# A change to a kernel

A Trainium2 kernel in raw Bass. Each change is traced through the code before it is run; then its result is given, and at the end why.

## The inputs

The reference program's inputs, by name, type and shape:

~~~text
x: float32 [16, 128, 512]
ctx_1024: float32 [16, 128, 256]
fside_BxSx2_0: float32 [16, 128, 2]
L0_attn_W_Q: float32 [16, 512, 128]
L0_attn_b_Q: float32 [16, 128]
L0_attn_W_K: float32 [16, 512, 128]
L0_attn_b_K: float32 [16, 128]
L0_attn_W_V: float32 [16, 512, 128]
L0_attn_b_V: float32 [16, 128]
L0_attn_W_O: float32 [16, 128, 512]
L0_attn_b_O: float32 [512]
L0_xattn_Wq: float32 [512, 512]
L0_xattn_Wkv: float32 [256, 1024]
L0_xattn_Wout: float32 [512, 512]
L0_xattn_bout: float32 [512]
L0_ffn_router_w: float32 [32, 512]
L0_ffn_e_bias: float32 [32]
L0_ffn_W_gate: float32 [32, 512, 256]
L0_ffn_W_up: float32 [32, 512, 256]
L0_ffn_W_down: float32 [32, 256, 512]
L0_ffn_shared_gate: float32 [512, 512]
L0_ffn_shared_up: float32 [512, 512]
L0_ffn_shared_down: float32 [512, 512]
L1_attn_weight_qkv: float32 [1536, 512]
L1_attn_weight_out: float32 [512, 512]
L1_xattn_Wq: float32 [512, 2048]
L1_xattn_Wk: float32 [256, 2048]
L1_xattn_Wv: float32 [256, 2048]
L1_xattn_Wo: float32 [2048, 512]
L1_xattn_gq: float32 [128]
L1_xattn_gk: float32 [128]
L1_ffn_gate_w: float32 [8, 512]
L1_ffn_gate_proj: float32 [8, 352, 512]
L1_ffn_up_proj: float32 [8, 352, 512]
L1_ffn_down_proj: float32 [8, 512, 352]
~~~

## The kernel

This version passes the check below. Parts that the changes do not touch are left out, as marked.

~~~python
from contextlib import ExitStack
import numpy as np
import concourse.bass as bass
from concourse import mybir
from concourse.alu_op_type import AluOpType
F32 = mybir.dt.float32
F32R = mybir.dt.float32r
I32 = mybir.dt.int32
U32 = mybir.dt.uint32
ALU = mybir.AluOpType
ACT = mybir.ActivationFunctionType
AX = mybir.AxisListType
P = 128
D = 512
C = D // P
B = 16
# ... lines 17 to 19 left out
def done(n):
    return n + 1 + LEAD
def landed(n):
    return 16 * (n + 1)
class Stage:
    def __init__(self, nc, ctx, name):
        self.nc, self.ctx, self.name, self.used = nc, ctx, name, []
        ctx.callback(self.clear)
# ... lines 28 to 31 left out
    def sbuf(self, name, shape, dt=F32):
        return self.ctx.enter_context(self.nc.sbuf_tensor(f"{self.name}_{name}", shape, dt))
    def sem(self, name):
        self.used.append(self.nc.alloc_semaphore(f"{self.name}_{name}"))
        return self.used[-1]
    def sems(self, *names):
        return [self.sem(n) for n in names]
def head_start(engine, *sems):
    for s in sems:
        engine.sem_inc(s, LEAD)
def carry_wait(engine, still):
    engine.memset(still[:], 0.0)
def heads(ap, n):
    return ap.rearrange("p (h d) -> p h d", h=n)
def split_product(nc, ps, a_hi, a_lo, b_hi, b_lo, start=True, stop=True):
# ... lines 47 to 53 stand in the diff
    QK = "qk" if rope else "kq"
    with ExitStack() as ctx:
        st = Stage(nc, ctx, name)
        pQ, pK, pV, pA, pB, pS, pP, pO = psum
        rows_of = {"q": C, "k": KC, "v": KC, "o": H}
        raw, raw_in = staged.tile, staged.parts
# ... lines 60 to 62 left out
        xin = st.sbuf("xin", [P, D])
        xall = st.sbuf("xall", [P, B, D])
# ... lines 65 to 108 left out
        c_in, x_in, y_in, ctx_in, b_in, out_st = st.sems("c_in", "x_in", "y_in", "ctx_in", "b_in", "out_st")
        w_hi = {n: st.sem(f"hi_{n}") for n in KINDS}
        w_lo = {n: st.sem(f"lo_{n}") for n in KINDS}
        pe_x, pe_q, pe_k, pe_v = st.sems("pe_x", "pe_q", "pe_k", "pe_v")
        pe_qt, pe_kt, pe_s, pe_pt, pe_z, pe_o = st.sems("pe_qt", "pe_kt", "pe_s", "pe_pt", "pe_z", "pe_o")
# ... lines 114 to 116 left out
        v_tq, v_tk, v_q, v_k, v_v = st.sems("v_tq", "v_tk", "v_q", "v_k", "v_v")
# ... lines 118 to 145 left out
        def is_batch(b, n):
            return isinstance(b, int) and b == n
        @block.sync
        def _(sp):
            def weights(n, g):
# ... lines 151 to 154 left out
                part = w[:, H * g:H * g + H] if n == "o" else w[:, :, D * g:D * g + D]
                sp.dma_start(raw[:, RAW[n], 0:rows_of[n], :], part).then_inc(raw_in[RAW[n]], 16)
            def context(u, b):
                if rms:
                    sp.wait_ge(g_lo, done(u - 1))
                    sp.dma_start(src[:], w_dram["ctxT"][:, b]).then_inc(ctx_in, 16)
            def biases(g):
                if rope:
                    for n in "qkv":
                        sp.dma_start(bias[n][:], w_dram["b" + n][D * g:D * g + D].partition_broadcast(P)).then_inc(b_in, 16)
            def slot(g, b, par, first=False, last=False):
                u = B * g + b
                if g == 0 and before_last(b):
                    sp.wait_ge(pe_x, done(b + 1))
                    sp.dma_start(xin[:], x_src[b + 2]).then_inc(x_in, 16)
                if first:
                    weights("o", 0)
                    sp.dma_start(yall[:], x_src.rearrange("b p d -> p b d")).then_inc(y_in, 16)
# ... lines 173 to 176 left out
                if is_batch(b, 1) and g < G - 1:
                    for n in "qkv":
                        weights(n, g + 1)
                if ends(b) and g < G - 1:
                    if rope:
                        sp.wait_ge(v_v, done(u))
                    biases(g + 1)
                    weights("o", g + 1)
                if background and g >= G - 2:
                    background(sp, u - B * (G - 2))
# ... lines 187 to 192 stand in the diff
            def store(b):
# ... lines 194 to 204 stand in the diff
            store(B - 1)
            if keep is None:
                sp.wait_ge(out_st, 16 * B)
        @block.scalar
        def _(act):
            head_start(act, act_x, act_qt, act_kt, act_e, act_z, act_pt, act_hi)
            if rope:
                for n in tab:
                    act.dma_start(tab[n][:], w_dram[n]).then_inc(c_in, 16)
                act.dma_start(bo[:], w_dram["bo"].partition_broadcast(P)).then_inc(c_in, 16)
            else:
                act.dma_start(g2[:, 0, :], w_dram["gq"].partition_broadcast(P)).then_inc(c_in, 16)
                act.dma_start(g2[:, 1, :], w_dram["gk"].partition_broadcast(P)).then_inc(c_in, 16)
            def take_x(b):
                act.wait_ge(pe_x, done(b))
                nc.scalar.copy(xall[:, b, :], pP[:, :]).then_inc(act_x, 1)
            def source(g, b, par):
# ... lines 222 to 226 left out
                if rms:
                    act.wait_ge(ctx_in, landed(u))
                    copy = nc.scalar.copy(s_hi[:, par], src[:])
                copy.then_inc(act_hi, 1)
            def take_z(u):
                act.wait_ge(pe_z, done(u))
                act.wait_ge(pe_o, done(u - 1))
# ... lines 234 to 275 left out
        def _(pool):
# ... lines 277 to 280 left out
            def source(g, b, par):
# ... lines 282 to 350 left out
        def _(dve):
# ... lines 352 to 456 left out
            dve.wait_ge(c_in, 16 * n_const)
            if rms:
# ... lines 459 to 463 left out
            add_output(G - 1, B - 1)
            normed(B - 1)
        @block.tensor
# ... lines 467 to 475 stand in the diff
                    pe.wait_ge(w_lo[n], rows_of[n] * g + c + 1)
            def project(n, ps, a_hi, a_lo, g, b, par, sem):
                for c in range(rows_of[n]):
# ... lines 479 to 481 left out
                step.then_inc(sem, 1)
# ... lines 483 to 488 left out
            def turn_q(u):
                pe.wait_ge(v_q if rope else v_tq, done(u))
# ... lines 491 to 494 left out
            def turn_k(u):
                pe.wait_ge(v_k, done(u))
# ... lines 497 to 550 left out
            project("v", pV, s_hi, s_lo, 0, 0, 0, pe_v)
            turn_q(0)
            turn_k(0)
            each_unit(pe, slot)
# ... lines 555 to 561 stand in the diff
    W = 32
    NBLK = NH * W // P
    ROUNDS = NBLK // 4
    HB = NH // 2
    KC = C if causal else w_dram["ctxT"].shape[2]
    SCALE = float(1.0 / np.sqrt(float(DH)))
    LAG = plan["lag"]
    SUBS = W // DH
    with ExitStack() as ctx:
        st = Stage(nc, ctx, name)
        pS = banks[:, 0:2, :]
        pJ, pT, pP, pO, pZ0, pZ1 = (banks[:, n, :] for n in range(2, 8))
# ... lines 574 to 579 left out
        xin = st.sbuf("xin", [P, D])
# ... lines 581 to 588 left out
        ones = st.sbuf("ones", [P, SUBS, W])
# ... lines 590 to 621 left out
        c_in, x_in, r_in, ctx_in, out_st = st.sems("c_in", "x_in", "r_in", "ctx_in", "out_st")
        w_hi, w_lo = ({n: st.sem(f"{s}_{n}") for n in KINDS} for s in ("hi", "lo"))
        w_in = staged.w_in
        act_sh, g_sl, v_xl, zl = st.sems("act_sh", "g_sl", "v_xl", "zl")
        pe_x, pe_q, pe_k, pe_v, pe_t, pe_s, pe_pt, pe_z0, pe_z1, pe_o = st.sems(
            "pe_x", "pe_q", "pe_k", "pe_v", "pe_t", "pe_s", "pe_pt", "pe_z0", "pe_z1", "pe_o")
        act_x, act_v, act_t, act_e, act_pt, act_zt, act_tab = st.sems("act_x", "act_v", "act_t", "act_e", "act_pt", "act_zt", "act_tab")
        v_q, v_k, v_sm, v_nm, v_low, v_r0, v_r1, v_z0, v_z1, v_y, v_st, v_mv, v_yn, v_tab = st.sems(
# ... lines 630 to 637 left out
        def each_batch(engine, slot):
# ... lines 639 to 646 left out
            with engine.Fori(0, B // 2 - 2) as i:
# ... lines 648 to 650 left out
            for b in (B - 2, B - 1):
                for s in range(UN):
                    slot(b, s, b % 2, ahead=b < B - 1)
# ... lines 654 to 660 stand in the diff
                sp.dma_start(src[:], w_dram["ctxT"][:, 0]).then_inc(ctx_in, 16)
            if "o" not in staged.raw:
# ... lines 663 to 669 stand in the diff
                    sp.dma_start(src[:], w_dram["ctxT"][:, b + 1]).then_inc(ctx_in, 16)
            def store(b):
                if keep is None:
                    sp.wait_ge(v_yn, done(b))
                    sp.dma_start(x_dst(b), yn[:]).then_inc(out_st, 16)
            def next_residual(b):
                sp.wait_ge(v_y, done(b))
                sp.dma_start(xres[:], x_src(b + 1)).then_inc(r_in, 16)
# ... lines 678 to 691 left out
            if keep is None:
                sp.wait_ge(out_st, landed(B))
        @block.scalar
        def _(act):
# ... lines 696 to 698 left out
            if rope:
                act.dma_start(pos[:], w_dram["pos"]).then_inc(c_in, 16)
                act.dma_start(freq[:], w_dram["freq"]).then_inc(c_in, 16)
# ... lines 702 to 786 left out
        def _(pool):
# ... lines 788 to 799 left out
            def rotated(b, t):
# ... lines 801 to 803 left out
                nc.gpsimd.tensor_tensor(o[:, :, 0:DH], heads(tc[t][:], NH), heads(ts[t][:], NH), ALU.add).then_inc(g_sem, 1)
# ... lines 805 to 808 left out
            def take_z_lo(b):
                pool.wait_ge(act_zt, done(b))
                nc.gpsimd.tensor_tensor(z_lo[:], zn[:], z_hi[:].bitcast(F32), ALU.subtract).then_inc(zl, 1)
# ... lines 812 to 814 left out
            def residual(b):
                if rope:
                    pool.wait_ge(r_in, landed(b))
# ... lines 818 to 823 left out
            def slot(b, s, par, back=True, ahead=True, older=True):
                if causal and s % 2:
# ... lines 826 to 830 left out
                for e in plan["pool"][s]:
                    if e == "c" and ahead:
                        context_lo(b + 1)
                    if e in ("q", "k") and ahead and rope:
# ... lines 835 to 842 stand in the diff
            context_lo(0)
            split_lo("v")
            if rope:
# ... lines 846 to 987 left out
        @block.tensor
        def _(pe):
            head_start(pe, pe_x, pe_q, pe_k, pe_v, pe_t, pe_s, pe_pt, pe_z0, pe_z1, pe_o)
# ... lines 991 to 1000 stand in the diff
                for i in range(first, behind):
                    c, k = divmod(i, 3)
                    a = (a_lo, a_hi, a_hi)[k][:, c, :]
                    w = (hi[n], lo[n], hi[n])[k][:, c, :]
                    last = nc.tensor.matmul(ps[:, :], a, w, start=i == 0, stop=i == 3 * rows_of[n] - 1)
                if behind == 3 * rows_of[n]:
                    last.then_inc(sem, 1)
            def project_q(b, parts):
                if parts[0] == 0:
                    pe.wait_ge(v_xl, done(b))
                project("q", pJ, x_hi, x_lo, pe_q, parts)
# ... lines 1012 to 1031 left out
            def place(s, j):
                r, block_ = s % 4, 4 * (s // 4) + j
                return 4 * block_ + r, slice(W * r, W * r + W), block_
# ... lines 1035 to 1131 left out
PLAN_8 = {
    "lag": 3,
    "pe": [
        ["x", "s", "p", ("o2", 8, 12)],
        ["p", ("q", 0, 3), "pv"],
        ["s", "rp", "p", ("q", 3, 9)],
        ["p", ("q", 9, 12), "pv", "rx"],
        ["s", "p", ("k", 0, 3), "rl", ("k", 3, 6)],
        ["p", ("v", 0, 3), "pv", ("v", 3, 6), 0],
        ["s", "p", ("o", 0, 2), 1, ("o", 2, 4), 2],
        ["p", ("o", 4, 6), 3, ("o", 6, 8), "pv"],
# ... lines 1143 to 1159 stand in the diff
class Chain:
    def __init__(self, engine, sem):
        self.engine, self.sem, self.n = engine, sem, 0
    def __call__(self, ins):
        self.n += 1
        ins.then_inc(self.sem, 1)
        self.engine.wait_ge(self.sem, self.n)
def in_turns(engine, slot, rounds, ring, rest=0):
    slot(0, 0, back=False)
    with engine.Fori(0, rounds - 1) as i:
# ... lines 1170 to 1174 left out
    for n in range(rest):
        slot(rounds, n, ahead=n < rest - 1)
def following(i, n, ring):
# ... lines 1178 to 1183 stand in the diff
        self.parts = [st.sem(f"{name}_in{n}") for n in range(3)]
    def fetch(self, engine, n, source):
        rows = source.shape[1]
        engine.dma_start(self.tile[:, n, 0:rows], source).then_inc(self.parts[n], 16)
class StagedNarrow:
    def __init__(self, st, tile, name, w_dram):
        short = w_dram["wk"].shape[1] < C
        self.w_dram = w_dram
        places = {"q": tile[:, 0], "k": tile[:, 1, 0:2], "v": tile[:, 1, 2:4], "o": tile[:, 2]}
        self.raw = places if short else {n: tile[:, i] for i, n in enumerate("qkv")}
        self.w_in = {n: st.sem(f"{name}_in_{n}") for n in "qkvo"}
    def fetch(self, engine, n):
        engine.dma_start(self.raw[n], self.w_dram["w" + n]).then_inc(self.w_in[n], 16)
class SharedExpert:
    def __init__(self, nc, st, psum, ident, xall, staged, base, first, count):
        self.nc, self.ident, self.xall, self.base, self.first = nc, ident, xall, base, first
        self.COUNT = count
        self.pX, self.pG, self.pU, self.pO = psum[0:4]
        self.wg, self.wu, self.wd = (staged.tile[:, n] for n in range(3))
        self.wg_in, self.wu_in, self.wd_in = staged.parts
        self.xT = st.sbuf("sxT", [P, 2, C, P])
        self.gate = st.sbuf("gate", [P, C, P])
        self.h = self.gate
        self.pe_x, self.pe_g, self.pe_u, self.pe_o = st.sems("pe_x", "pe_g", "pe_u", "pe_o")
        self.act_x, self.act_g, self.v_h, self.v_b = st.sems("act_x", "act_g", "v_h", "v_b")
    def scalar(self, act):
        nc = self.nc
        head_start(act, self.act_x, self.act_g)
        for k in range(-1, self.COUNT):
            if k >= 0:
                act.wait_ge(self.pe_g, done(k))
                act.wait_ge(self.pe_o, done(k - 1))
# ... lines 1216 to 1269 left out
class CappedRouter:
    NE, K, NG, CAP, DROPPED = 32, 4, 8, 80, 80 * 32
    PAIRS = B // 2
    CHOSEN, PLACED = 23, 7
    def __init__(self, nc, st, tri, ones, ident, xall, w_dram, packed, ready):
        self.nc, self.tri, self.ones, self.ident, self.xall, self.w_dram = nc, tri, ones, ident, xall, w_dram
        self.packed, self.ready = packed, ready
        NE, K, NG = self.NE, self.K, self.NG
        self.rw = st.sbuf("rw", [P, C, NE])
        self.iota = st.sbuf("iota", [P, P])
        self.bias = st.sbuf("bias", [P, NE])
        self.limit = st.sbuf("limit", [P, NE])
        self.xT = st.sbuf("rxT", [P, C, P])
        self.es, self.den = st.sbuf("es", [P, 2, NE]), st.sbuf("den", [P, 2, NE])
        self.score = st.sbuf("score", [P, B, NE])
        self.biased, self.masked = st.sbuf("biased", [P, 2, NE]), st.sbuf("masked", [P, 2, NE])
        self.larger, self.sums = st.sbuf("larger", [P, 2 * NG, 2]), st.sbuf("sums", [P, 2 * NG, 2])
        self.two, self.either = st.sbuf("two", [P, 2 * NG]), st.sbuf("either", [P, 2 * NG])
        self.gscore, self.gmask = st.sbuf("gscore", [P, 2, NG]), st.sbuf("gmask", [P, 2, NG])
        self.gtop, self.gtopi, self.gtopf = st.sbuf("gtop", [P, 2, 8]), st.sbuf("gtopi", [P, 2, 8], U32), st.sbuf("gtopf", [P, 2, 8])
        self.geq = st.sbuf("geq", [P, 2, 3, NG])
        self.top, self.topi, self.topf = st.sbuf("top", [P, 2, 8]), st.sbuf("topi", [P, 2, 8], U32), st.sbuf("topf", [P, B, 8])
        self.hot, self.sel = st.sbuf("hot", [P, 2, K, NE]), st.sbuf("sel", [P, 2, NE])
        self.carry, self.pos, self.over = st.sbuf("carry", [P, NE]), st.sbuf("pos", [P, 2, NE]), st.sbuf("over", [P, 2, NE])
        self.prod, self.rowf = st.sbuf("prod", [P, 2, K, NE]), st.sbuf("rowf", [P, 2, K])
        self.rows = st.sbuf("rows", [P, B, K], U32)
        self.c_in, self.pe_x, self.pe_l, self.pe_c, self.act_x, self.act_s, self.v_c, self.v_r, self.v_p, self.sent = st.sems(
            "c_in", "pe_x", "pe_l", "pe_c", "act_x", "act_s", "v_c", "v_r", "v_p", "sent")
# ... lines 1298 to 1316 left out
    def count(self, pe, p, bank):
        NE = self.NE
        pe.wait_ge(self.v_r, self.chosen(p, 23))
        first, second = self.sel[:, 0], self.sel[:, 1]
# ... lines 1321 to 1342 left out
        vec, v_r, NE = self.nc.vector, self.v_r, self.NE
# ... lines 1344 to 1360 left out
        vec, v_r, NE, NG = self.nc.vector, self.v_r, self.NE, self.NG
# ... lines 1362 to 1377 left out
    def by_expert(self, dve, p):
        vec, v_r, NE, K = self.nc.vector, self.v_r, self.NE, self.K
# ... lines 1380 to 1393 left out
    def place(self, dve, p, bank):
        vec, v_p, NE, K = self.nc.vector, self.v_p, self.NE, self.K
        each = [P, 2, NE]
        dve.wait_ge(self.pe_c, done(p))
        vec.tensor_tensor(self.pos[:], bank[:, 2 * NE:4 * NE].rearrange("p (b e) -> p b e", b=2),
                          self.carry[:].unsqueeze(1).to_broadcast(each), ALU.add).then_inc(v_p, 1)
        dve.wait_ge(v_p, self.placed(p, 1))
        vec.tensor_tensor(self.carry[:], bank[:, 4 * NE:5 * NE], self.carry[:], ALU.add).then_inc(v_p, 1)
        vec.tensor_tensor(self.over[:], self.pos[:], self.limit[:].unsqueeze(1).to_broadcast(each), ALU.is_ge).then_inc(v_p, 1)
        dve.wait_ge(v_p, self.placed(p, 3))
        vec.scalar_tensor_tensor(out=self.pos[:], in0=self.over[:], scalar=2.0 * self.DROPPED, in1=self.pos[:],
                                 op0=ALU.mult, op1=ALU.add).then_inc(v_p, 1)
        dve.wait_ge(v_p, self.placed(p, 4))
        vec.tensor_tensor(self.prod[:], self.hot[:], self.pos[:].unsqueeze(2).to_broadcast([P, 2, K, NE]), ALU.mult).then_inc(v_p, 1)
        dve.wait_ge(v_p, self.placed(p, 5))
        vec.tensor_reduce(self.rowf[:], self.prod[:], AX.X, ALU.add).then_inc(v_p, 1)
        dve.wait_ge(v_p, self.placed(p, 6))
        vec.tensor_scalar(self.rows[:, 2 * p:2 * p + 2], self.rowf[:], float(self.DROPPED), None, ALU.min).then_inc(v_p, 1)
    def send(self, pool, p, n):
        if n == 0:
            if p == 0:
                for s, value in self.ready:
                    pool.wait_ge(s, value)
            pool.wait_ge(self.v_p, self.placed(p, 7))
        b, k = 2 * p + n // self.K, n % self.K
        self.nc.gpsimd.indirect_dma_start(self.packed, bass.IndirectOffsetOnAxis(ap=self.rows[:, b, k:k + 1], axis=0),
                                          self.xall[:, b, :], None, bounds_check=self.NE * self.CAP - 1,
                                          oob_is_err=False).then_inc(self.sent, 16)
    def weigh(self, dve, v, weight, hot, prod, wt, wsum):
        vec, NE, K = self.nc.vector, self.NE, self.K
        step = Chain(dve, v)
# ... lines 1425 to 1434 left out
def late_routing(nc, name, psum, router, weight, shared, prefetch):
    LAST = router.PAIRS - 1
    with ExitStack() as ctx:
        st = Stage(nc, ctx, name)
        pX, pC = psum[4:6], psum[6]
        part = shared(st)
        hot, prod = (part.base[:, b].rearrange("p (b e) -> p b e", b=B) for b in (B - 2, B - 1))
        wt, wsum = st.sbuf("wt", [P, B, router.K]), st.sbuf("wsum", [P, B])
        v_w = st.sem("v_w")
        block = ctx.enter_context(nc.Block())
        @block.sync
        def _(sp):
# ... lines 1447 to 1452 stand in the diff
            pool.wait_ge(router.sent, 16 * router.K * B)
        @block.scalar
        def _(act):
# ... lines 1456 to 1459 left out
            part.scalar(act)
# ... lines 1461 to 1477 left out
        def _(pe):
# ... lines 1479 to 1482 left out
            router.count(pe, LAST - 1, pC)
            part.begin(pe)
            pe.wait_ge(router.v_p, router.placed(LAST - 1, 2))
            router.count(pe, LAST, pC)
# ... lines 1487 to 1493 stand in the diff
        pX, pL, pC = psum[0:2], psum[2:4], psum[4:6]
        rw = st.sbuf("rw", [P, C, NE])
        iota = st.sbuf("iota", [P, P])
# ... lines 1497 to 1499 left out
        hot = st.sbuf("hot", [P, K, B, NE])
# ... lines 1501 to 1509 left out
        npair, first = st.sbuf("npair", [P, NE]), st.sbuf("first", [P, NE + 1])
        past, before = st.sbuf("past", [P, NP, NE]), st.sbuf("before", [P, NP, NE])
        texp, tsum = st.sbuf("texp", [P, NP]), st.sbuf("tsum", [P, NP])
        c_in, pe_x, pe_l, pe_c, act_x, act_e, v_l, v_sel, v_c, v_p, v, sent, tabled = st.sems(
            "c_in", "pe_x", "pe_l", "pe_c", "act_x", "act_e", "v_l", "v_sel", "v_c", "v_p", "v", "sent", "tabled")
        block = ctx.enter_context(nc.Block())
        @block.sync
        def _(sp):
            sp.dma_start(rw[:], w_dram["rw"]).then_inc(c_in, 16)
            sp.dma_start(iota[:], w_dram["iota"]).then_inc(c_in, 16)
# ... lines 1520 to 1525 stand in the diff
                pool.wait_ge(v_p, g + 1)
                for b in range(b0, b0 + size):
                    for k in range(K):
                        nc.gpsimd.indirect_dma_start(packed, bass.IndirectOffsetOnAxis(ap=target[:, b, k:k + 1], axis=0), xall[:, b, :],
                                                     None, bounds_check=NE * REGION - 1, oob_is_err=False).then_inc(sent, 16)
            pool.wait_ge(sent, 16 * K * B)
        @block.scalar
        def _(act):
            head_start(act, act_x)
            for b in range(B):
                act.wait_ge(pe_x, done(b))
# ... lines 1537 to 1541 left out
        def _(dve):
            vec = nc.vector
            step = Chain(dve, v)
            dve.wait_ge(c_in, 32)
# ... lines 1546 to 1564 left out
            def place(g):
                b0, size = GROUPS[g]
                own = slice(b0, b0 + size)
                dve.wait_ge(pe_c, g + 1)
                for n in range(size):
                    step(vec.tensor_tensor(carry[:, b0 + n + 1], carry[:, b0 + n], pC[g % 2][:, P + NE * n:P + NE * n + NE], ALU.add))
                step(vec.tensor_tensor(pos[:, own], pC[g % 2][:, 0:NE * size].rearrange("p (b e) -> p b e", b=size), carry[:, own], ALU.add))
                step(vec.tensor_tensor(prod[:, :, own], hot[:, :, own], pos[:, own].unsqueeze(1).to_broadcast([P, K, size, NE]), ALU.mult))
                step(vec.tensor_reduce(rowf[:, own].rearrange("p b k -> p k b"), prod[:, :, own], AX.X, ALU.add))
                vec.tensor_copy(target[:, own], rowf[:, own]).then_inc(v_p, 1)
# ... lines 1575 to 1605 left out
        def _(pe):
            head_start(pe, pe_x, pe_l)
            def turn_x(b):
# ... lines 1609 to 1611 left out
                last.then_inc(pe_x, 1)
# ... lines 1613 to 1621 left out
            def count(g):
# ... lines 1623 to 1627 left out
                nc.tensor.matmul(pC[g % 2][:, 0:NE * size], tri[:], own, start=True, stop=True)
                nc.tensor.matmul(pC[g % 2][:, P:P + NE * size], ones[:], own, start=True, stop=True).then_inc(pe_c, 1)
            turn_x(0)
            pe.wait_ge(c_in, 32)
            for b in range(B):
                if b + 1 < B:
# ... lines 1634 to 1640 stand in the diff
    NE, F, R = 32, 256, 8
    def __init__(self, st, w_dram):
        self.w_dram = w_dram
        self.wg = st.sbuf("wg", [P, self.R, C, self.F])
        self.wu = st.sbuf("wu", [P, self.R, C, self.F])
        self.wd = st.sbuf("wd", [P, self.R, self.F // P, D])
        self.w_in = [st.sem(f"w_in{n}") for n in range(self.R)]
    def load(self, sp, e, n):
        for t, name in ((self.wg, "wg"), (self.wu, "wu"), (self.wd, "wd")):
            sp.dma_start(t[:, n], self.w_dram[name][e]).then_inc(self.w_in[n], 16)
# ... lines 1651 to 1657 stand in the diff
        st = Stage(nc, ctx, "m")
        pX, pG, pU, pO = psum[0:2], psum[2:4], psum[4:6], psum[6:8]
        wg, wu, wd, w_in = weights.wg, weights.wu, weights.wd, weights.w_in
# ... lines 1661 to 1667 stand in the diff
            "z_out", "pe_x", "pe_g", "pe_u", "pe_o", "act_g", "act_y", "v_x", "v_h")
        block = ctx.enter_context(nc.Block())
        @block.sync
        def _(sp):
            def load(i, n):
                sp.dma_start(xe[:, n, :], packed[R * i + n]).then_inc(x_in[n], 16)
                if not (isinstance(i, int) and i == 0):
                    weights.load(sp, R * i + n, n)
            def store(i, n):
                sp.wait_ge(act_y, done(R * i + n))
                sp.dma_start(result[0:NE * CAP].rearrange("(e r) d -> e r d", r=CAP)[R * i + n], ye[:, n % 2, :]).then_inc(y_out[n % 2], 16)
            for n in range(2):
                sp.sem_inc(y_out[n], 16)
            for n in range(R):
                load(0, n)
            sp.dma_start(result[NE * CAP:NE * CAP + 1, :], zero[0:1, :]).then_inc(z_out, 16)
            with sp.Fori(0, NE // R - 1) as i:
                for n in range(R):
                    sp.wait_ge(pe_o, done(R * i + n))
# ... lines 1687 to 1691 left out
            for n in range(2):
                sp.wait_ge(y_out[n], landed(NE // 2))
# ... lines 1694 to 1728 left out
        def _(pe):
# ... lines 1730 to 1735 left out
            def up(ps, w, n, sem):
# ... lines 1737 to 1740 left out
                last.then_inc(sem, 1)
            def down(i, n):
# ... lines 1743 to 1747 left out
                last.then_inc(pe_o, 1)
# ... lines 1749 to 1763 left out
class RoutedWeights:
    NE, F, FC = 8, 352, 3
    def __init__(self, st, w_dram, expert, tile):
        self.w_dram, self.expert, self.tile = w_dram, expert, tile
# ... lines 1768 to 1775 stand in the diff
        sp.dma_start(self.raw["g"][:, w], self.w_dram["wg"][e]).then_inc(self.gate_in[w], 16)
        sp.dma_start(self.raw["u"][:, w], self.w_dram["wu"][e]).then_inc(self.up_in[w], 16)
        for part, name in zip(self.each_down(self.raw["d"], w), ("wd01", "wd2")):
            sp.dma_start(part, self.w_dram[name][e]).then_inc(self.d_in[w], 16)
def routed_experts(nc, psum, ident, packed, result, weights, NP):
    F, FC, R = weights.F, weights.FC, 4
    NT = 2 * NP
    ROUNDS, REST = NT // R, NT % R
    LAST = (ROUNDS, REST - 1) if REST else (ROUNDS - 1, R - 1)
    rows = [P, P, F - 2 * P]
# ... lines 1786 to 1792 stand in the diff
        x_hi, x_lo = (st.sbuf(n, [P, 2, C, P], F32R) for n in ("x_hi", "x_lo"))
        gate = st.sbuf("gate", [P, 2, F])
# ... lines 1795 to 1801 stand in the diff
            "pe_x", "pe_g", "pe_u", "pe_h", "pe_o", "act_x", "act_g", "act_h", "v_x", "v_y", "v_h", "v_hl")
        block = ctx.enter_context(nc.Block())
        def later(i, n):
# ... lines 1805 to 1832 stand in the diff
            for w in range(REST // 2):
                refill(ROUNDS - 1, w)
            for n in range(REST, R):
# ... lines 1836 to 1838 left out
            for n in range(R):
                sp.wait_ge(y_out[n], landed(ROUNDS + (n < REST)))
        @block.scalar
        def _(act):
            head_start(act, act_x, act_g, act_h, act_gate, act_d)
            def take_x(i, n):
                act.wait_ge(pe_x, done(R * i + n))
                act.wait_ge(pe_u, done(R * i + n - 2))
                nc.scalar.copy(x_hi[:, n % 2], pX[:, :]).then_inc(act_x, 1)
            def take_h(i, n):
                act.wait_ge(pe_h, done(R * i + n))
                act.wait_ge(pe_o, done(R * i + n - 2))
                nc.scalar.copy(h_hi[:, n % 2, 0:2], pH[:, 0:2 * P])
                nc.scalar.copy(h_hi[0:rows[2], n % 2, 2], pH[0:rows[2], 2 * P:3 * P]).then_inc(act_h, 1)
            def split_gate(i, w):
                act.wait_ge(gate_in[w], landed(i))
                act.wait_ge(pe_g, done(R * i + 2 * w - 3))
                nc.scalar.copy(hi["g"][:, w], raw["g"][:, w]).then_inc(act_gate, 1)
            def split_d(i, w):
                act.wait_ge(d_in[w], 32 * (i + 1))
                act.wait_ge(pe_o, done(R * i + 2 * w - 3))
                first, second = zip(each_down(hi["d"], w), each_down(raw["d"], w))
# ... lines 1861 to 1994 left out
def combine(nc, name, base, result, rows, weight, x_dst, K, shared=None, ahead=None):
    R = 4
    with ExitStack() as ctx:
        st = Stage(nc, ctx, name)
        got = st.sbuf("got", [P, R, K, D])
        acc = st.sbuf("acc", [P, R, D])
# ... lines 2001 to 2007 left out
        g_in, y_out = ([st.sem(f"{s}{n}") for n in range(R)] for s in ("g_in", "y_out"))
        g_c, g_ve, g_rs, v_k, v_acc, v_st, v_mv, v_yn = st.sems("g_c", "g_ve", "g_rs", "v_k", "v_acc", "v_st", "v_mv", "v_yn")
        if shared:
            part = shared(st)
# ... lines 2012 to 2024 left out
        def _(sp):
# ... lines 2026 to 2035 left out
            for n in range(R):
                sp.wait_ge(y_out[n], landed(B // R))
        @block.gpsimd
        def _(pool):
# ... lines 2040 to 2043 left out
            def gather(b):
                n = b % R
                pool.wait_ge(v_acc, done(b - R))
                for k in range(K):
                    nc.gpsimd.indirect_dma_start(got[:, n, k, :], None, result,
                                                 bass.IndirectOffsetOnAxis(ap=rows[:, b, k:k + 1], axis=0)).then_inc(g_in[n], 16)
# ... lines 2050 to 2057 left out
            for b in range(B):
                norm(b)
                if b + R < B:
                    gather(b + R)
# ... lines 2062 to 2078 stand in the diff
                carry_wait(nc.vector, still)
                nc.vector.bn_aggr(mv[:, n], stats[:, n]).then_inc(v_mv, 1)
            def normed(i, n):
                dve.wait_ge(g_rs, done(R * i + n))
                dve.wait_ge(y_out[n], landed(i))
                nc.vector.tensor_scalar(yn[:, n], acc[:, n], mv[:, n, 0:1], rstd[:, n:n + 1], ALU.subtract, ALU.mult).then_inc(v_yn, 1)
            if shared:
                head_start(dve, part.v_h, part.v_b)
                b = 0
# ... lines 2088 to 2100 stand in the diff
                normed(B // R - 1, R - 1)
                return
            tile(0, 0)
            with dve.Fori(0, B // R - 1) as i:
# ... lines 2105 to 2114 left out
REGION = B * P
def decoder(nc, x, ctxT, c, out):
    def scratch(name, rows):
        return nc.dram_tensor(name, [rows, D], F32, kind="Internal").ap()
    x1, x2, x3 = (scratch(f"x{n}", B * P).rearrange("(b p) d -> b p d", p=P) for n in range(1, 4))
    packed1, result1 = scratch("packed1", 32 * 80), scratch("result1", 32 * 80 + 1)
    packed2, result2 = scratch("packed2", 8 * REGION), scratch("result2", NP2 * 2 * P)
    def of(prefix):
        return {n[2:]: a for n, a in c.items() if n.startswith(prefix)}
    with ExitStack() as ctx:
        st = Stage(nc, ctx, "all")
        banks = ctx.enter_context(nc.psum_tensor("bank", [P, 8, 512], F32))
        psum = [banks[:, n, :] for n in range(8)]
        ident, tri, ones = (st.sbuf(n, [P, P]) for n in ("ident", "tri", "ones"))
        zero = st.sbuf("zero", [P, D])
# ... lines 2130 to 2135 stand in the diff
        with nc.Block() as block:
# ... lines 2137 to 2146 stand in the diff
            def _(pool):
                nc.gpsimd.memset(zero[:], 0.0).then_inc(g_z, 1)
        def zero_rows(sp, v):
            for packed in (packed1, packed2):
                n = -(-packed.shape[0] // (2 * B * P))
                part = packed.rearrange("(v p n) d -> v p n d", v=2 * B, n=n)[v]
                r = part.shape[0]
# ... lines 2154 to 2159 stand in the diff
            for n, kind in enumerate(("sg", "su", "sd")):
                staged_c.fetch(sp, n, c["c_" + kind])
# ... lines 2162 to 2175 stand in the diff
                return lambda st: SharedExpert(nc, st, psum, ident, xall, staged_c, base, first, count)
# ... lines 2177 to 2190 stand in the diff
            with ExitStack() as routed:
                weights = RoutedWeights(Stage(nc, routed, "nw"), w, expert, tile)
                spread_routing(nc, "r", psum, tri, ones, ident, xall, w, packed2, 8, weight, rows, weights, NP2)
                routed_experts(nc, psum, ident, packed2.rearrange("(t r) d -> t r d", r=P), result2, weights, NP2)
            combine(nc, "fc", xall, result2, rows, weight, out, 2)
# ... lines 2196 to 2270 left out
    for part in (layout_l0_attn, layout_l0_xattn, layout_moe, layout_l1_attn, layout_l1_xattn):
# ... lines 2272 to 2278 left out
~~~

## The check

Each version is built for the chip and then run in the instruction-level simulator with its race detector on. The run must end, and the outputs must be finite and agree with the reference within bounds. A version can fail by a data race, a semaphore race, a deadlock, NaN or inf, wrong values, a read of memory that it has not written, or a refusal by the build. The simulator fills memory that was never written with NaN and refuses most reads of bytes that still belong to an earlier tile. The race detector takes semaphore waits and drains, with what follows from them, as order. Queue order serves between TensorE's matmuls and transposes, except in the row-tile case below; on another engine it does not order a compute instruction's write after an earlier compute instruction's read, whatever the distance. It also counts as data races, when nothing orders them, two engines on one PSUM bank and 32-partition quadrant, reads included; two matmuls from different row tiles of one tiling mode into one bank and quadrant; and two Pool instructions in which different Q7 cores both read or both write the same 16 partitions, the cores being counted from each operand's start partition. A wait on an engine's compute instruction covers its earlier compute instructions. Most reads of SBUF or PSUM bytes last written under another tensor's name are refused, padding included.

## Change 1, to the kernel above

~~~diff
--- before.py
+++ after.py
@@ -47,7 +47,7 @@
     nc.tensor.matmul(ps, a_lo, b_hi, start=start, stop=False)
     nc.tensor.matmul(ps, a_hi, b_lo, start=False, stop=False)
     return nc.tensor.matmul(ps, a_hi, b_hi, start=False, stop=stop)
-def wide_attention(nc, name, psum, ident, x_src, x_dst, w_dram, staged, rope=None, rms=None, background=None, keep=None, ahead=None):
+def wide_attention(nc, name, psum, ident, x_src, x_dst, w_dram, staged, head, rope=None, rms=None, background=None, keep=None, ahead=None, head_ready=False):
     G, H = 4, 4
     KC = C if rope else w_dram["ctxT"].shape[2]
     KINDS = "qkvo"
@@ -187,6 +187,8 @@
                 if ahead and g == G - 1 and is_batch(b, B - 2):
                     for n in "kvo":
                         sp.wait_ge(w_lo[n], rows_of[n] * G)
+                    if keep is None:
+                        sp.wait_ge(out_st, 16 * (B - 4))
                     ahead(sp)
                 if g == G - 1 and not is_batch(b, 0) and not is_batch(b, 1):
                     store(b - 2)
@@ -194,11 +196,11 @@
                 if keep is None:
                     sp.wait_ge(v_yn, done(b))
                     sp.dma_start(x_dst[b], yall[:, b, :]).then_inc(out_st, 16)
-            sp.dma_start(xin[:], x_src[0]).then_inc(x_in, 16)
+            if not head_ready:
+                head.fetch(sp)
+            sp.dma_start(xin[:], x_src[1]).then_inc(x_in, 16)
             context(0, 0)
             biases(0)
-            sp.wait_ge(pe_x, done(0))
-            sp.dma_start(xin[:], x_src[1]).then_inc(x_in, 16)
             context(1, 1)
             each_unit(sp, slot)
             store(B - 2)
@@ -467,9 +469,13 @@
         def _(pe):
             head_start(pe, pe_x, pe_q, pe_k, pe_v, pe_qt, pe_kt, pe_s, pe_pt, pe_z, pe_o)
             def turn_x(b):
-                pe.wait_ge(x_in, landed(b))
+                t = head.tile if is_batch(b, 0) else xin
+                if is_batch(b, 0):
+                    pe.wait_ge(head.x_in, 16)
+                else:
+                    pe.wait_ge(x_in, landed(b - 1))
                 for c in range(C):
-                    step = nc.tensor.transpose(pP[:, P * c:P * c + P], xin[:, P * c:P * c + P], ident[:])
+                    step = nc.tensor.transpose(pP[:, P * c:P * c + P], t[:, P * c:P * c + P], ident[:])
                 step.then_inc(pe_x, 1)
             def ready(n, g, b, c):
                 if is_batch(b, 0):
@@ -555,7 +561,7 @@
             u = G * B - 1
             probs_v(u, 1)
             output(G - 1, B - 1)
-def narrow_attention(nc, name, banks, ident, x_src, x_dst, w_dram, NH, plan, staged, rope=False, causal=False, keep=None, router=None, ahead=None):
+def narrow_attention(nc, name, banks, ident, x_src, x_dst, w_dram, NH, plan, staged, head, rope=False, causal=False, keep=None, router=None, ahead=None, head_ready=False):
     DH = D // NH
     H = 4
     UN = NH // H
@@ -654,7 +660,8 @@
         @block.sync
         def _(sp):
             sp.sem_inc(out_st, 16)
-            sp.dma_start(xin[:], x_src(0)).then_inc(x_in, 16)
+            if not head_ready:
+                head.fetch(sp)
             if router:
                 router.load(sp)
             if rope:
@@ -663,7 +670,8 @@
                 sp.dma_start(raw["o"], w_dram["wo"]).then_inc(w_in["o"], 16)
             sp.dma_start(xres[:], x_src(0)).then_inc(r_in, 16)
             def next_tiles(b):
-                sp.wait_ge(pe_x, done(b))
+                if not (isinstance(b, int) and b == 0):
+                    sp.wait_ge(pe_x, done(b))
                 sp.dma_start(xin[:], x_src(b + 1)).then_inc(x_in, 16)
                 if rope:
                     sp.wait_ge(g_sl, done(b))
@@ -835,8 +843,8 @@
                         rotated(b + 1, e)
                     if e == "zl" and back:
                         take_z_lo(b - 1)
-                    if isinstance(e, int) and b % 2 and b >= 5:
-                        router.send(pool, b // 2 - 2, e)
+                    if isinstance(e, int) and (b % 2, e >= 4) in ((1, False), (0, True)) and b >= 5:
+                        router.send(pool, (b - 1) // 2 - 2, e)
                     if e == "n" and older:
                         norm(b - 2)
                         residual(b - 1)
@@ -991,10 +999,15 @@
             if router:
                 head_start(pe, router.pe_x, router.pe_l, router.pe_c)
             def turn_x(b):
-                pe.wait_ge(x_in, landed(b))
+                first = isinstance(b, int) and b == 0
+                t = head.tile if first else xin
+                if first:
+                    pe.wait_ge(head.x_in, 16)
+                else:
+                    pe.wait_ge(x_in, landed(b - 1))
                 pe.wait_ge(act_v, done(b - 1))
                 for c in range(C):
-                    last = nc.tensor.transpose(pJ[:, P * c:P * c + P], xin[:, P * c:P * c + P], ident[:])
+                    last = nc.tensor.transpose(pJ[:, P * c:P * c + P], t[:, P * c:P * c + P], ident[:])
                 last.then_inc(pe_x, 1)
             def project(n, ps, a_hi, a_lo, sem, parts):
                 first, behind = parts
@@ -1143,17 +1156,17 @@
     ],
     "dve": [["x", "s", "z0"], ["y"], ["s", "n"], ["r4", "q"], ["z1", "s", "k"], [], ["s", "r1", "r3"], ["r2"]],
     "act": [["c"], [], [], ["rx"], ["rs", "zt"], ["v", 0], [1, 2], [3]],
-    "pool": [["c"], [], ["n"], ["q"], [0, 1], ["zl", "k", 2], [3, 4, 5], [6, 7]],
+    "pool": [["c", 4], [5], ["n", 6], ["q", 7], [0], ["zl", "k", 1], [2], [3]],
 }
 PLAN_4 = {
     "lag": 2,
     "pe": [
-        ["x", "s", "p", ("o2", 0, 6), "pv", ("o2", 6, 12)],
+        ["s", "x", "p", ("o2", 0, 6), "pv", ("o2", 6, 12)],
         ["p", ("q", 0, 12)],
         ["s", "p", ("k", 0, 6), "pv", 0, ("k", 6, 12)],
         ["p", ("v", 0, 6), 1, ("v", 6, 12)],
     ],
-    "dve": [["x", "s", "z0"], ["y", "q"], ["s", "n", "z1"], ["k", "zt"]],
+    "dve": [["s", "x", "z0"], ["y", "q"], ["s", "n", "z1"], ["k", "zt"]],
     "act": [[], [], [0], ["zt", 1, "v"]],
     "pool": [[], [], ["n"], []],
 }
@@ -1178,6 +1191,12 @@
     return (i, n + 1) if n < ring - 1 else (i + 1, 0)
 def preceding(i, n, ring):
     return (i, n - 1) if n else (i - 1, ring - 1)
+class FirstTile:
+    def __init__(self, st, tile, name, source):
+        self.tile, self.source = tile, source
+        self.x_in = st.sem(f"{name}_first_in")
+    def fetch(self, engine):
+        engine.dma_start(self.tile[:], self.source).then_inc(self.x_in, 16)
 class Staged:
     def __init__(self, st, tile, name):
         self.tile = tile
@@ -1447,6 +1466,8 @@
             prefetch(sp)
         @block.gpsimd
         def _(pool):
+            for n in range(router.K, 2 * router.K):
+                router.send(pool, LAST - 2, n)
             for p in (LAST - 1, LAST):
                 for n in range(2 * router.K):
                     router.send(pool, p, n)
@@ -1487,7 +1508,7 @@
             part.tensor(pe)
 def spread_routing(nc, name, psum, tri, ones, ident, xall, w_dram, packed, NE, weight, rows, weights, NP):
     K, PAIR = 2, 2 * P
-    GROUPS = ((0, 2), (2, 2), (4, 4), (8, 4), (12, 4))
+    GROUPS = [(b, 2) for b in range(0, B, 2)]
     group_of = [g for g, (_, size) in enumerate(GROUPS) for _ in range(size)]
     with ExitStack() as ctx:
         st = Stage(nc, ctx, name)
@@ -1520,6 +1541,9 @@
             sp.wait_ge(tabled, 2)
             for w in range(2):
                 weights.load(sp, weights.number(sp, 0, w), w)
+            sp.wait_ge(sent, 16 * K * B)
+            for w in range(2):
+                weights.load_x(sp, packed.rearrange("(t r) d -> t r d", r=P), weights.place(sp, 0, w), w)
         @block.gpsimd
         def _(pool):
             for g, (b0, size) in enumerate(GROUPS):
@@ -1634,7 +1658,7 @@
                     turn_x(b + 1)
                 logit(b)
                 g = group_of[b]
-                if g and b == GROUPS[g][0] + 1:
+                if g and b == GROUPS[g][0]:
                     count(g - 1)
             count(len(GROUPS) - 1)
 class CappedWeights:
@@ -1651,7 +1675,7 @@
     def load_first(self, sp):
         for n in range(self.R):
             self.load(sp, n, n)
-def capped_experts(nc, psum, ident, packed, result, zero, weights, xe):
+def capped_experts(nc, psum, ident, packed, result, zero, weights, xe, ye):
     NE, CAP, F, R = weights.NE, 80, weights.F, weights.R
     FC = F // P
     with ExitStack() as ctx:
@@ -1661,7 +1685,6 @@
         xT = st.sbuf("xT", [P, 2, C, CAP])
         gate = st.sbuf("gate", [P, 2, FC, CAP])
         h = st.sbuf("h", [P, 2, FC, CAP])
-        ye = st.sbuf("ye", [CAP, 2, D])
         x_in = [st.sem(f"x_in{n}") for n in range(R)]
         y_out = [st.sem(f"y_out{n}") for n in range(2)]
         z_out, pe_x, pe_g, pe_u, pe_o, act_g, act_y, v_x, v_h = st.sems(
@@ -1768,8 +1791,15 @@
         self.shape = {"g": [P, 2, C, self.F], "u": [P, 2, C, self.F], "d": [P, 2, self.FC, D]}
         self.raw = {k: st.sbuf(f"w{k}", self.shape[k]) for k in "gud"}
         self.gate_in, self.up_in, self.d_in = ([st.sem(f"{s}{w}") for w in range(2)] for s in ("gate_in", "up_in", "d_in"))
+        self.xe = st.sbuf("xe", [P, 4, D])
+        self.x_in = [st.sem(f"x_in{n}") for n in range(4)]
     def each_down(self, t, w):
         return t[:, w, 0:2], t[0:self.F - 2 * P, w, 2]
+    def place(self, sp, i, w):
+        return sp.value_load(self.tile[0:1, bass.ds(2 * i + w, 1)], min_val=0, max_val=self.NE * REGION // P - 2)
+    def load_x(self, sp, packed, t, w):
+        for n in (2 * w, 2 * w + 1):
+            sp.dma_start(self.xe[:, n, :], packed[t + n % 2]).then_inc(self.x_in[n], 16)
     def number(self, sp, i, w):
         return sp.value_load(self.expert[0:1, bass.ds(2 * i + w, 1)], min_val=0, max_val=self.NE - 1)
     def load(self, sp, e, w):
@@ -1786,7 +1816,6 @@
     with ExitStack() as ctx:
         st = Stage(nc, ctx, "n")
         pX, pH, pG, pU, pO = psum[0], psum[1], psum[2:4], psum[4:6], psum[6:8]
-        xe = st.sbuf("xe", [P, R, D])
         shape, raw = weights.shape, weights.raw
         hi = {k: st.sbuf(f"w{k}_hi", shape[k], F32R) for k in "gud"}
         lo = {k: st.sbuf(f"w{k}_lo", shape[k], F32R) for k in "gud"}
@@ -1795,7 +1824,8 @@
         h = st.sbuf("h", [P, 2, F])
         h_hi, h_lo = (st.sbuf(n, [P, 2, FC, P], F32R) for n in ("h_hi", "h_lo"))
         ye = st.sbuf("ye", [P, R, D])
-        x_in, y_out = ([st.sem(f"{s}{n}") for n in range(R)] for s in ("x_in", "y_out"))
+        xe, x_in = weights.xe, weights.x_in
+        y_out = [st.sem(f"y_out{n}") for n in range(R)]
         gate_in, up_in, d_in, each_down = weights.gate_in, weights.up_in, weights.d_in, weights.each_down
         act_gate, act_d, v_gate, v_up, g_u, g_d = st.sems("act_gate", "act_d", "v_gate", "v_up", "g_u", "g_d")
         pe_x, pe_g, pe_u, pe_h, pe_o, act_x, act_g, act_h, v_x, v_y, v_h, v_hl = st.sems(
@@ -1805,28 +1835,21 @@
             return (i, n + 2) if n < 2 else (i + 1, n - 2)
         @block.sync
         def _(sp):
-            def place(i, w):
-                return sp.value_load(weights.tile[0:1, bass.ds(2 * i + w, 1)], min_val=0, max_val=packed.shape[0] - 2)
-            def load_x(t, w):
-                for n in (2 * w, 2 * w + 1):
-                    sp.dma_start(xe[:, n, :], packed[t + n % 2]).then_inc(x_in[n], 16)
             def store(i, n):
                 sp.wait_ge(v_y, done(R * i + n))
                 sp.dma_start(result.rearrange("(t r) d -> t r d", r=P)[R * i + n], ye[:, n, :]).then_inc(y_out[n], 16)
             for n in range(R):
                 sp.sem_inc(y_out[n], 16)
             def refill(i, w):
-                e, t = weights.number(sp, i + 1, w), place(i + 1, w)
+                e, t = weights.number(sp, i + 1, w), weights.place(sp, i + 1, w)
                 sp.wait_ge(pe_x, done(R * i + 2 * w + 1))
-                load_x(t, w)
+                weights.load_x(sp, packed, t, w)
                 sp.wait_ge(v_gate, done(2 * i + w))
                 sp.wait_ge(g_u, done(2 * i + w))
                 sp.wait_ge(g_d, done(2 * i + w))
                 weights.load(sp, e, w)
                 for n in (2 * w, 2 * w + 1):
                     store(i, n)
-            for w in range(2):
-                load_x(place(0, w), w)
             with sp.Fori(0, ROUNDS - 1) as i:
                 for w in range(2):
                     refill(i, w)
@@ -2062,17 +2085,21 @@
         @block.vector
         def _(dve):
             head_start(dve, v_k, v_acc, v_st, v_mv, v_yn)
-            def tile(i, n):
+            def tile(i, n, shared_last=False):
                 b = R * i + n
                 dve.wait_ge(g_in[n], 16 * K * (i + 1))
                 dve.wait_ge(v_yn, done(b - R))
                 for k in range(K):
                     if k:
                         dve.wait_ge(v_k, done((K - 1) * b + k - 1))
-                    prev = acc[:, n] if k else base[:, b]
+                    prev = acc[:, n] if k else part.xall[:, b] if shared_last else base[:, b]
                     ins = nc.vector.scalar_tensor_tensor(out=acc[:, n], in0=got[:, n, k, :], scalar=weight[:, b, k:k + 1], in1=prev,
                                                          op0=ALU.mult, op1=ALU.add)
-                    ins.then_inc(v_k if k < K - 1 else v_acc, 1)
+                    ins.then_inc(v_k if k < K - 1 or shared_last else v_acc, 1)
+                if shared_last:
+                    dve.wait_ge(part.pe_o, done(b - part.first))
+                    dve.wait_ge(v_k, done((K - 1) * b + K - 1))
+                    nc.vector.tensor_tensor(acc[:, n], part.pO[:, :], acc[:, n], ALU.add).then_inc(v_acc, 1)
                 dve.wait_ge(v_acc, done(b))
                 nc.vector.bn_stats(stats[:, n], acc[:, n]).then_inc(v_st, 1)
                 dve.wait_ge(v_st, done(b))
@@ -2088,13 +2115,13 @@
                 for k in range(part.COUNT + 1):
                     if k < part.COUNT:
                         part.hidden(dve, k)
-                    if k:
+                    if 0 < k < part.COUNT:
                         part.add(dve, k - 1)
                     until = min(part.first + k, (k + 1) * B // part.COUNT, B)
                     while b < until:
-                        if b >= part.first:
+                        if part.first <= b < B - 1:
                             dve.wait_ge(part.v_b, done(b - part.first))
-                        tile(b // R, b % R)
+                        tile(b // R, b % R, shared_last=b == B - 1)
                         if b:
                             normed((b - 1) // R, (b - 1) % R)
                         b += 1
@@ -2130,6 +2157,9 @@
         tile = st.sbuf("staged", [P, 3, C, D])
         c_in, packed_out, g_z = st.sems("c_in", "packed_out", "g_z")
         staged_a, staged_c, staged_e = (Staged(st, tile, n) for n in "ace")
+        first_x = st.sbuf("first_x", [P, D])
+        steps = [t.rearrange("l (j n) d -> j l n d", n=8) for t in (x2, x3)]
+        head_a, head_b, head_d, head_e = (FirstTile(st, first_x, n, t[0]) for n, t in (("a", x), ("b", x1), ("d", steps[0]), ("e", x3)))
         staged_b, staged_d = (StagedNarrow(st, tile, n, of(f"{n}_")) for n in "bd")
         def first_of(w):
             return [(n, w["w" + kind][:, :, 0:D]) for n, kind in enumerate("qkv")]
@@ -2137,10 +2167,11 @@
             @block.sync
             def _(sp):
                 sp.dma_start(ident[:], c["ident"]).then_inc(c_in, 16)
+                head_a.fetch(sp)
+                sp.dma_start(tri[:], c["tri"]).then_inc(c_in, 16)
+                sp.dma_start(ones[:], c["ones"]).then_inc(c_in, 16)
                 for n, source in first_of(of("a_")):
                     staged_a.fetch(sp, n, source)
-                sp.dma_start(tri[:], c["tri"]).then_inc(c_in, 16)
-                sp.dma_start(ones[:], c["ones"]).then_inc(c_in, 16)
                 sp.wait_ge(g_z, 1)
                 sp.wait_ge(c_in, 48)
             @block.gpsimd
@@ -2154,6 +2185,7 @@
                 sp.dma_start(part, zero[0:r].unsqueeze(1).to_broadcast([r, n, D])).then_inc(packed_out, 16)
         zeroed_rows = [(packed_out, 2 * 2 * B * 16)]
         def fetch_b(sp):
+            head_b.fetch(sp)
             for n in "qkvo":
                 staged_b.fetch(sp, n)
         def fetch_c(sp):
@@ -2162,14 +2194,15 @@
         def fetch_e(sp):
             for n, source in reversed(first_of(of("e_"))):
                 staged_e.fetch(sp, n, source)
-        wide_attention(nc, "a", psum, ident, x, x1, of("a_"), staged_a, rope=True, background=zero_rows, ahead=fetch_b)
+        wide_attention(nc, "a", psum, ident, x, x1, of("a_"), staged_a, head_a, rope=True, background=zero_rows, ahead=fetch_b,
+                       head_ready=True)
         with ExitStack() as moe:
             sc = Stage(nc, moe, "moe1")
             xall = sc.sbuf("xall", [P, B, D])
             w = of("c_")
             router = CappedRouter(nc, sc, tri, ones, ident, xall, w, packed1, zeroed_rows)
             narrow_attention(nc, "b", banks, ident, lambda b: x1[b], None, {**of("b_"), "ctxT": ctxT}, 32,
-                             PLAN_8, staged_b, rope=True, keep=xall, router=router, ahead=fetch_c)
+                             PLAN_8, staged_b, head_b, rope=True, keep=xall, router=router, ahead=fetch_c, head_ready=True)
             base, weight = sc.sbuf("base", [P, B, D]), sc.sbuf("weight", [P, B, 4])
             EARLY = 5
             def some(first, count):
@@ -2177,14 +2210,14 @@
             with ExitStack() as routed:
                 weights = CappedWeights(Stage(nc, routed, "cw"), w)
                 late_routing(nc, "cd", psum, router, weight, some(0, EARLY), weights.load_first)
-                capped_experts(nc, psum, ident, packed1.rearrange("(e r) d -> e r d", r=80), result1, zero, weights, base[0:80, B - weights.R:B])
+                capped_experts(nc, psum, ident, packed1.rearrange("(e r) d -> e r d", r=80), result1, zero, weights,
+                               base[0:80, B - weights.R:B], base[0:80, EARLY:EARLY + 2])
             combine(nc, "cc", base, result1, router.rows, weight, x2, 4, some(EARLY, B - EARLY), staged_d.fetch)
-        steps = [t.rearrange("l (j n) d -> j l n d", n=8) for t in (x2, x3)]
-        narrow_attention(nc, "d", banks, ident, lambda b: steps[0][b], lambda b: steps[1][b], of("d_"), 16, PLAN_4, staged_d, causal=True, ahead=fetch_e)
+        narrow_attention(nc, "d", banks, ident, lambda b: steps[0][b], lambda b: steps[1][b], of("d_"), 16, PLAN_4, staged_d, head_d, causal=True, ahead=fetch_e)
         with ExitStack() as moe:
             sc = Stage(nc, moe, "moe2")
             xall = sc.sbuf("xall", [P, B, D])
-            wide_attention(nc, "e", psum, ident, x3, None, {**of("e_"), "ctxT": ctxT}, staged_e, rms=True, keep=xall)
+            wide_attention(nc, "e", psum, ident, x3, None, {**of("e_"), "ctxT": ctxT}, staged_e, head_e, rms=True, keep=xall)
             weight, rows = sc.sbuf("weight", [P, B, 2]), sc.sbuf("rows", [P, B, 2], U32)
             expert, tile = (sc.sbuf(n, [P, NP2], I32) for n in ("expert", "tile"))
             w = of("f_")
~~~

### Trace

1. The diff, in order.
- `wide_attention`: new `head`, `head_ready`. The sync engine waits on `out_st` before `ahead`. Batch 0 comes from `head.tile`, `xin` starts at batch 1, and the `x_in` counts drop by one.
- `narrow_attention`: the same for `xin`/`x_in`. The `router.send` condition and index change.
- Plans: `PLAN_8` pool entries move. `PLAN_4` has "s" before "x" on TensorE and VectorE.
- `FirstTile`: tile `first_x`, four semaphores.
- `late_routing`: four extra sends. `spread_routing`: eight groups of two, earlier `count`, and `load_x` moved in.
- `capped_experts`: `ye` becomes a slice of `base`. `RoutedWeights` owns `xe`, `x_in`, `place`, `load_x`.
- `combine`: the last batch adds the shared expert straight from `pO`.
- `decoder`: head tiles, DMA order, call arguments.

2. Wide `x_in` counts. Sync issues `x_src[1]` first, so `x_in` reaches 16, and `turn_x(1)` waits `landed(0)` = 16. Slot b=0 waits `pe_x` at `done(1)` and then loads batch 2, giving 32 = `landed(1)` for `turn_x(2)`. Slot 13 loads batch 15, the 15th increment, 240 = `landed(14)`. Could the first unguarded `xin` load hit a reader? Batch 0 no longer reads `xin`, so nothing reads it before that load.

3. `head_b.fetch` at g=3, b=14 in stage a. It reads `x1[0]` from DRAM, written by `store(0)`. Stores issued before `ahead` are for slots 2 to 13, that is batches 0 to 11, twelve DMAs. The wait is 16*(16-4) = 192, exactly their full total, so no partial count from a later DMA can meet it. The Trainium skill's DMA page says only the full increment shows that data landed, and the full total is what is waited for. The wait cannot hang, since `store(12)` is not needed for it. The same fetch overwrites `first_x`, read by TensorE at `turn_x(0)`; sync has already waited for `pe_x` far above `done(0)`. Closed on both sides.

4. The other heads. Stage b has `head_ready=True` and waits `head_b.x_in` at 16, which `fetch_b` raises. Stages d and e have it False and fetch in their own block, after x2 and x3 were drained by `y_out` in `combine` and by `out_st` at `landed(B)` in d. `fetch_e` does not fetch the head, so there is no double increment. `head_a` is fetched in the first block. `c_in` still totals 48 from `ident`, `tri`, `ones`.

5. Narrow `x_in`. `next_tiles(0)` loads batch 1 with no `pe_x` wait, raising `x_in` to 16 = `landed(0)`. `next_tiles(1)` waits `pe_x` at `done(1)` and gives 32. Batch 15 waits `landed(14)` = 240. The calls to `next_tiles` are left out. If one came with a loop expression for 0, it would only wait more.

6. Router sends. With (b%2, e>=4) and p=(b-1)//2-2: b=5 sends pair 0, entries 0 to 3; b=6 gives 5//2-2 = 0, entries 4 to 7. b=14 gives 13//2-2 = 4, entries 4 to 7. b=15 gives 5, entries 0 to 3. Pair 5 entries 4 to 7 come in `late_routing` as `LAST - 2` = 5. Pairs 6 and 7 follow. Total 5*8+4+4+16 = 64 sends, 1024 = `16 * router.K * B`. Entries 4 to 7 carry no wait, but entry 0 on the same engine waited for `placed(p, 7)`, and `rows` has its own place per batch. No entry is lost or doubled.

7. `PLAN_4` order. Could "s" before "x" make a cycle? TensorE and VectorE were moved together. `turn_x` waits for `x_in` and `act_v` of the previous batch. ScalarE's body and the "s" bodies are left out. On the printed lines the first consumer of "x", the `("q", 0, 12)` projection, is still in slot 1. No cycle can be shown.

8. `spread_routing`. Groups (0,2),(2,2)...(14,2). At b=2, `logit(2)` then `count(0)`, needing choices of batches 0 and 1, whose logits are issued. At b=14, `count(6)`, then `count(7)` at the end. Columns used in a `pC` bank are 0:16 and 128:144, inside 512. `place` waits `pe_c` at g+1 and pool waits `v_p` at g+1, both up to 8. The interior waits of `count` are left out.

9. `load_x` in `spread_routing`. Sync waits `sent` at 16*2*16 = 512, the full scatter total, before reading `packed`. The `tile` table is read after `tabled` at 2; its writers are left out. The bound is 8*2048//128-2 = 126, equal to the former `packed.shape[0] - 2`. `x_in` receives its first 16 per slot here, as it did before at the start of the next block. The `nw` stage outlives both calls, so nothing clears it between.

10. `ye = base[0:80, 5:7]`. `xe` is `base[0:80, 8:16]`, disjoint. `late_routing` puts batches 0 to 4 in `base`, and `hot`/`prod` use 14 and 15. Batches 5 and 6 are produced later by `combine`, which starts after `capped_experts` waits `y_out` in full. The bytes stay under `base`'s name. Is anything useful destroyed? No batch of 5 or 6 is in `base` yet.

11. Space around the capped weights. Old `capped_experts` held 2560+1280+1280+4096 = 9216 bytes; now 5120. `late_routing` holds 4096+2048+256+64 = 6464. With `first_x` at 2048 the new peak is 8512, under the old 9216. Other peaks grow by 2 KiB, and `spread_routing` by 8 KiB while `routed_experts` is level on `xe`; those totals cannot be formed.

12. `combine` with COUNT=11, first=5. k=1 runs `add(0)`; k=10 runs `hidden(10)` and `add(9)`, batch 14, with until=min(15,16,16)=15. k=11 skips `add`, until=16, and b=15 runs with `shared_last`. Batches 5 to 14 wait `v_b` at `done(0)` to `done(9)`. For b=15, K=4: v_k before is 45; the four instructions bring 49 above the head start, and the wait is `done(48)`, the same. `pe_o` at `done(10)` is unit 10, so no matmul is then in the `pO` bank. The final add has one PSUM input, legal on VectorE by the skill's PSUM page, and alone raises `v_acc` for b=15. `v_b` now ends one short. TensorE's last need would be for unit 9; the lines before `ahead` are left out. `prev` starts from `part.xall[:, 15]`, matching a `base` that is xall plus the shared output.

13. Weighing. No printed line fails. The riskiest new access is the early read of `x1[0]`, closed by `sp.wait_ge(out_st, 16 * (B - 4))` with exactly twelve stores issued. Next is the last-batch `pO` read, closed by `dve.wait_ge(part.pe_o, done(b - part.first))`. What remains is the unseen part of the `PLAN_4` swap and any unseen waiter on the last `v_b`. The forecast is a pass.

Verdict before the run: it passes the check (chance of passing: 79 in 100).

### Result

The version passed the check. It also gave the right result on a Trainium2 chip.

## Why change 1 passed

A near version failed with a semaphore race:

~~~text
SemaphoreRace: SP (I-277) waits for semaphore $129 a_out_st >= 16, which can be met by SP (I-240) (incremented it to 16) and also by SP (I-268) (incremented it to 192): on hardware the wait may pass after either.
~~~

From that version to this one:

~~~diff
--- before.py
+++ after.py
@@ -188,5 +188,6 @@
                     for n in "kvo":
                         sp.wait_ge(w_lo[n], rows_of[n] * G)
-                    sp.wait_ge(out_st, 16)
+                    if keep is None:
+                        sp.wait_ge(out_st, 16 * (B - 4))
                     ahead(sp)
                 if g == G - 1 and not is_batch(b, 0) and not is_batch(b, 1):
~~~

The easiest place to break is `head_b.fetch(sp)` in `fetch_b`. It runs inside stage a and reads `x1[0]`, which that stage's `store(0)` writes by DMA.

At g = 3, b = 14 the `ahead` lines stand before `store(b - 2)`. The stores already issued are those of slots 2 to 13, batches 0 to 11: twelve DMAs, all raising `out_st`. The line `sp.wait_ge(out_st, 16 * (B - 4))` asks for 16 * 12 = 192, their full total, so it passes only when every one, `store(0)` included, has landed.

The near version waited for 16 at the same place. Its message says that I-240, which took `out_st` to 16, and I-268, which took it to 192, can each meet the wait. Those values are the first and twelfth stores. The Trainium skill's DMA page gives the rule: each engine finishes separately, and DMAs sharing a semaphore can fill a lower count between them. Sixteen increments therefore do not prove that `store(0)` landed. A stale `x1[0]` on a chip is the likely harm, not run.

The guard `if keep is None` fits `store`, which raises `out_st` only then. The wait cannot hang, since it needs none of the later stores.

The trace in hindsight. The forecast was right. Step 3 decided it: twelve stores issued, 192 waited for, and `store(12)` not needed.

One figure is false. Step 11: "`spread_routing` by 8 KiB". `xe` adds 4 * 512 * 4 = 8192 bytes and `first_x`, alive throughout, adds 2048, so the growth is 10240 bytes, 10 KiB.

Steps 5, 7, 8, 9, 11 and 12 rested in part on left-out lines: the `next_tiles` calls, the "s" bodies, the waits in `count`, the writers of `tile`, the space totals, and waiters on the last `v_b`. The simulator pass settles those doubts for the checker. The chip run gave the right result, which shows no harm in that run.

To carry over. When a prefetch added to a stage reads what an earlier DMA of that stage stored, count the stores issued on the shared semaphore before the wait, and check that the wait asks for their full total rather than for one store's 16, unless the stores it does not count are ordered after the increments it counts.
